# A change to a kernel

A Trainium2 kernel in raw Bass. Each change is traced through the code before it is run; then its result is given, and at the end why.

## The inputs

The reference program's inputs, by name, type and shape:

~~~text
x: float32 [6250, 128]
src: int32 [200000]
dst: int32 [200000]
L0_gnn_kernel: float32 [256, 128]
L0_gnn_bias: float32 [128]
L1_gnn_Wq: float32 [128, 128]
L1_gnn_bq: float32 [128]
L1_gnn_Wk: float32 [128, 128]
L1_gnn_bk: float32 [128]
L1_gnn_Wv: float32 [128, 128]
L1_gnn_bv: float32 [128]
L1_gnn_gamma: float32 [128]
L1_gnn_beta: float32 [128]
~~~

## The kernel

This version passes the check below. Parts that the changes do not touch are left out, as marked.

~~~python
from contextlib import ExitStack
import numpy as np
import concourse.bass as bass
from concourse import mybir
P = 128
FP32 = mybir.dt.float32
BF16 = mybir.dt.bfloat16
FP16 = mybir.dt.float16
I32 = mybir.dt.int32
ALU = mybir.AluOpType
ACT = mybir.ActivationFunctionType
AX = mybir.AxisListType
N_NODES = 6250
N_EDGES = 200000
D = 128
# ... lines 16 to 18 left out
BINS = -(-N_NODES // P)
# ... lines 20 to 25 left out
T = 122
CHUNKS = -(-COLS // T)
# ... lines 28 to 30 left out
RANK_GROUPS = -(-BINS // RB)
PB = 6
OB = 42
ROWLEN = RB * T
BIG = 32768
tiles_of = lambda k: min(T, COLS - k * T)
pieces = lambda n, m: [(a, min(a + m, n)) for a in range(0, n, m)]
G = 3
slot_tiles = lambda k: -(-(min((k + 1) * T * P, N_EDGES) - k * T * P) // P)
# ... lines 40 to 47 left out
ROW = 3 * D + 2
W0 = D + 1
PAIRS = -(-BINS // 2)
LOT = 8
LOTS = -(-BINS // LOT)
TILES = (N_EDGES + BINS * (P - 1)) // P
RUN = T * P
CAPT = -(-(N_EDGES + RUN + P) // P)
LOCAL = P * P + RUN
# ... lines 57 to 64 left out
NT = 4
NODE_STEPS = -(-BINS // NT)
class Count:
    def __init__(self, sem):
        self.sem, self.n = sem, 0
    def inc(self, ins, by=1):
        ins.then_inc(self.sem, by)
        self.n += by
        return self.n
def build(nc, x, src, dst, k0, b0, wq, bq, wk, bk, wv, bv, gamma, beta, out):
    def sb(name, shape, dt):
        return nc.sbuf_tensor(name, shape, dt).__enter__()
    def sbp(phase, name, shape, dt):
        return phase.enter_context(nc.sbuf_tensor(name, shape, dt))
    def sem(name):
        return nc.semaphore(name).__enter__()
# ... lines 81 to 88 stand in the diff
    kv_d = dram("kv_table", [NODE_SLOTS, 2 * D], FP32)
    bank = [nc.psum_tensor(f"bank{i}", [P, 512], FP32).__enter__() for i in range(8)]
    ident = sb("ident", [P, P], FP32)
    identb = sb("identb", [P, P], BF16)
    iota1 = sb("iota1", [P, P], FP32)
# ... lines 94 to 102 left out
    vT = sbp(placed, "vT", [P, CHUNKS, P], FP32)
    nat_row = sbp(placed, "nat_row", [P, TT], I32)
# ... lines 105 to 113 left out
    iota_l = sbp(sorting, "iota_l", [P, P], FP16)
# ... lines 115 to 124 left out
    s_zero = sem("s_zero")
# ... lines 126 to 128 left out
    zeros = vT[:, :, :].rearrange("p a b -> p (a b)")
    zero_h = zeros[0:2 * RANK_GROUPS, 0:ROWLEN // 2].bitcast(FP16)
    with ExitStack() as phase:
        src_i = sbp(phase, "src_i", [P, COLS], I32)
        dst_e = sbp(phase, "dst_e", [P, COLS], I32)
        tmp_i = sbp(phase, "tmp_i", [P, COLS], I32)
# ... lines 135 to 139 left out
        with nc.Block() as block:
            c_pool = Count(sem("s_const"))
            @block.sync
            def _(sp):
                sp.wait_ge(s_pad, 2)
                with nc.allow_non_contiguous_dma("the last edges, one to a partition"):
                    for a, t in ((src, src_i), (dst, dst_e)):
                        sp.dma_start(t[:, 0:FULL], a[0:FULL * P].rearrange("(p c) -> p c", c=FULL))\
                          .then_inc(s_edge, 16)
                        sp.dma_start(t[0:TAIL, FULL:FULL + 1],
                                     a[FULL * P:N_EDGES].rearrange("(p c) -> p c", c=1)).then_inc(s_edge, 16)
                sp.wait_ge(s_xpad, 1)
                head = (BINS - 1) * P
                sp.dma_start(xs0[:, 0:BINS - 1, :],
                             x[0:head, :].rearrange("(n p) f -> p n f", p=P)).then_inc(s_x, 16)
                sp.dma_start(xs0[0:LAST_NODES, BINS - 1, :], x[head:N_NODES, :]).then_inc(s_x, 16)
            @block.scalar
            def _(a):
                for i, w in enumerate((wq, wk, wv)):
                    a.dma_start(wn[:, i, :], w).then_inc(s_wl, 16)
                a.dma_start(k0_s[:, :, :], k0.rearrange("(t p) f -> p t f", p=P)).then_inc(s_wl, 16)
                a.wait_ge(s_wl, 16 * 4)
            @block.gpsimd
            def _(g):
                iota = lambda t, **k: c_pool.inc(g.iota(t, allow_small_or_imprecise_dtypes=True, **k))
                iota(iota_b[:, :, :], pattern=[[1, BINS], [0, OB]], base=0, channel_multiplier=0)
                c_pool.inc(g.memset(earlier[:, :], 1.0))
                c_pool.inc(g.memset(ident[:, :], 0.0))
                c_pool.inc(g.memset(ones_b[:, :], 1.0))
                after(g, c_pool)
                c_pool.inc(g.affine_select(out=ident[:, :], in_=ident[:, :], compare_op=ALU.not_equal,
                                           fill=1.0, base=0, pattern=[[-1, P]], channel_multiplier=1))
                c_pool.inc(g.affine_select(out=earlier[:, :], in_=earlier[:, :], compare_op=ALU.is_gt, fill=0.0,
                                           base=0, pattern=[[1, P]], channel_multiplier=-1))
                g.memset(zeros, 0.0).then_inc(s_zset, 1)
                c_pool.inc(g.memset(acc[:, :, D:W0], 1.0))
                iota(iota_l[:, :], pattern=[[1, P]], base=0, channel_multiplier=0)
                iota(iota1[:, :], pattern=[[1, P]], base=1, channel_multiplier=0)
                iota(tcol_less[:, :], pattern=[[1, 1]], base=-1, channel_multiplier=1)
                iota(tcol[:, :], pattern=[[1, 1]], base=0, channel_multiplier=1)
                after(g, c_pool)
            @block.vector
            def _(v):
                c = Count(sem("s_v1"))
                v.memset(src_i[:, FULL:COLS], PAD_SRC).then_inc(s_pad, 1)
                v.memset(dst_e[:, FULL:COLS], 0).then_inc(s_pad, 1)
                v.memset(xs0[:, BINS - 1, :], 0.0).then_inc(s_xpad, 1)
                v.wait_ge(s_edge, 64)
                v.wait_ge(s_pad, 2)
                c.inc(v.tensor_scalar(out=tmp_i[:, :], in0=src_i[:, :], scalar1=7, scalar2=None,
                                      op0=ALU.arith_shift_right))
                after(v, c)
                c.inc(v.tensor_copy(bin_b[:, :], tmp_i[:, :]))
                c.inc(v.tensor_scalar(out=src_i[:, :], in0=src_i[:, :], scalar1=P - 1, scalar2=None,
                                      op0=ALU.bitwise_and))
                after(v, c)
                c.inc(v.tensor_scalar(out=tmp_i[:, :], in0=dst_e[:, :], scalar1=10, scalar2=None,
                                      op0=ALU.arith_shift_right))
                c.inc(v.tensor_scalar(out=src_i[:, :], in0=src_i[:, :], scalar1=8.0, scalar2=8.0,
                                      op0=ALU.mult, op1=ALU.add))
                c.inc(v.tensor_scalar(out=dst_e[:, :], in0=dst_e[:, :], scalar1=1023, scalar2=None,
                                      op0=ALU.bitwise_and))
                after(v, c)
                c.inc(v.tensor_tensor(out=pcs[:, 1, :], in0=src_i[:, :], in1=tmp_i[:, :], op=ALU.add))
                c.inc(v.tensor_copy(pcs[:, 0, :], dst_e[:, :]))
                after(v, c)
    with ExitStack() as phase:
# ... lines 207 to 221 left out
        rows = sbp(phase, "rows", [2 * RANK_GROUPS, 2, RB, T], FP16)
        posg = table("posg", [RANK_GROUPS, T], FP32)
        pos = table("pos", [T], FP32)
        pos_i = table("pos_i", [T], I32)
        dig_i = table("dig_i", [3, T], I32)
        dig = table("dig", [3, T], FP16)
        oh_j = table("oh_j", [JS, T], FP16)
        oh_w = table("oh_w", [BLK, T], FP16)
        pw = table("pw", [2, BLK, T], FP16)
# ... lines 231 to 234 left out
        v_i = table("v_i", [P], I32)
        dst0 = table("dst0", [2, P], I32)
        vt_i = table("vt_i", [P], I32)
        rT = table("rT", [P], BF16)
        te_i = table("te_i", [BINS - 1], I32)
# ... lines 240 to 247 left out
        slot_f = sbp(phase, "slot_f", [1, INC], I32)
        slot_row = sbp(phase, "slot_row", [1, 2, INC], I32)
        bin0_row = sbp(phase, "bin0_row", [1, 2, INC], I32)
# ... lines 251 to 254 left out
        rest = table("rest", [4, 2, D], FP32)
        hk3 = table("hk3", [2 * LOT, ROW], BF16)
# ... lines 257 to 260 left out
        run_row = sbp(phase, "run_row", [1, 2, 2, BINS], I32)
        end_row = sbp(phase, "end_row", [1, BINS], I32)
        tl_i = table("tl_i", [BINS], I32)
# ... lines 264 to 268 left out
        bt_i = table("bt_i", [TT], I32)
# ... lines 270 to 283 left out
        s_mid = sem("s_mid")
        s_lo = sem("s_lo")
        s_hkw = sem("s_hkw")
# ... lines 287 to 313 left out
        s_a0 = sem("s_a0")
        s_btab = sem("s_btab")
        s_bw2 = sem("s_bw2")
        s_bof = sem("s_bof")
        s_bins = sem("s_bins")
# ... lines 319 to 325 stand in the diff
        steps = [(k, a, b) for k in range(CHUNKS) for a, b in pieces(tiles_of(k), PB)]
        step0 = [sum(len(pieces(tiles_of(i), PB)) for i in range(k)) for k in range(CHUNKS + 1)]
        bins_of = pieces(BINS, RB)
        share = lambda i, n: bins_of[i * RANK_GROUPS // n:(i + 1) * RANK_GROUPS // n] if i < n else []
        group0 = [sum(groups0(i) for i in range(k)) for k in range(CHUNKS + 1)]
# ... lines 331 to 344 left out
        nodes = lambda u: range(2 * u, min(2 * u + 2, BINS))
        first_ranks = [(4 + i, bins_of[a:b]) for i, (a, b) in enumerate(pieces(RANK_GROUPS, 3))]
        NEXT = 4 + len(first_ranks)
        assert NEXT + step0[1] >= PAIRS + 5
        with nc.Block() as block:
            @block.sync
            def _(sp):
                sp.wait_ge(s_zset, 1)
                for i in range(2):
# ... lines 354 to 369 stand in the diff
                    if k >= 2:
                        sp.wait_ge(s_row[k % 2], 16 * (k // 2))
                    sp.dma_start(base_d[k % 2, :, 0:BINS, 0:m].rearrange("l b t -> b l t"), hl[:, k % 2, :, 0:m])\
                      .then_inc(s_bw[k % 2], 16)
                    sp.wait_ge(s_bw[k % 2], 16 * (k // 2 + 1))
# ... lines 375 to 379 left out
                def numbers(row, top):
                    _, regs = nc.values_load_multi_w_load_instructions(
                        row, engines=[mybir.EngineType.SP], min_val=0, max_val=top,
                        skip_runtime_bounds_check_because="counts of at most N_EDGES edges, beside a bin's start")
                    return regs
                def append_runs(k):
# ... lines 386 to 399 stand in the diff
                        begin = numbers(run_row[0:1, k % 2, 0, a:b], RUN)
                        to = numbers(run_row[0:1, k % 2, 1, a:b], (BINS - 1) * CAPT * P + N_EDGES)
# ... lines 402 to 409 stand in the diff
                    if k + 2 < CHUNKS:
                        base_rows(k + 2)
                    append_runs(k)
                sp.wait_ge(s_ends, 1)
                sp.wait_ge(s_cp[(CHUNKS - 1) % 2], 16 * BINS * ((CHUNKS - 1) // 2 + 1))
                for a, b in pieces(BINS, 2 * RUN_LOT):
                    to = numbers(end_row[0:1, a:b], (BINS - 1) * CAPT * P + N_EDGES)
                    for i in range(b - a):
                        sp.dma_start(bins_d[bass.ds(to[i], P)], bins_d[BINS * CAPT * P:BINS * CAPT * P + P])\
# ... lines 419 to 423 left out
            @block.gpsimd
            def _(g):
# ... lines 426 to 428 left out
                c.inc(g.memset(hk3[:, :, 3 * D:ROW], 0.0))
# ... lines 430 to 432 left out
                c.inc(g.affine_select(out=sel[:, :, :], in_=sel[:, :, :], compare_op=ALU.not_equal,
                                      fill=128.0, base=0, pattern=[[-1, RANK_GROUPS], [0, P]],
                                      channel_multiplier=1))
                c.inc(g.memset(hk3[:, :, 3 * D:3 * D + 1], 1.0))
                after(g, c)
                c.inc(g.affine_select(out=sel[:, :, :], in_=sel[:, :, :], compare_op=ALU.not_equal,
                                      fill=1.0, base=-RANK_GROUPS, pattern=[[-1, RANK_GROUPS], [0, P]],
                                      channel_multiplier=1))
                c.inc(g.affine_select(out=rank_w[:, :], in_=earlier[:, :], compare_op=ALU.not_equal,
                                      fill=float(BIG), base=0, pattern=[[-1, P]], channel_multiplier=1))
                c.inc(g.tensor_copy(identb[:, :], ident[:, :]))
                c.inc(g.tensor_copy(tcol_b[:, :], tcol[:, :]))
                iota(bin_at[:, :], pattern=[[CAPT, BINS]], base=0, channel_multiplier=0)
# ... lines 446 to 457 stand in the diff
                    for m, (a, b) in enumerate(lots_of(k)):
                        if tile0[k] + b - 1 >= RING0:
                            g.wait_ge(s_m0, last_use(*where(tile0[k] + b - 1 - RING0)) + 1)
                        for t in range(a, b):
                            g.indirect_dma_start(out=got[:, (tile0[k] + t) % RING0, :], out_offset=None, in_=hk_d,
                                                 in_offset=bass.IndirectOffsetOnAxis(dst0[:, k % 2, t:t + 1], 0))\
                             .then_inc(s_g[(lot0[k] + m) % GSEMS], 16)
                g.wait_ge(s_zero, 16 * 5)
                g.wait_ge(s_nrow, 1)
                g.wait_ge(s_end, 16 * BINS)
# ... lines 468 to 474 stand in the diff
            def _(v):
                c = Count(sem("s_v2"))
                iota_p = bank[3][:, 0:P]
                def one_hot(o, io, numbers):
                    n, m = o.shape[1], o.shape[2]
                    return v.tensor_tensor(out=o, in0=io[:, 0:n, 0:m],
                                           in1=numbers.unsqueeze(1).to_broadcast([P, n, m]), op=ALU.is_equal)
                def bins_one_hot(k, parts=range(3)):
# ... lines 483 to 485 left out
                    for j in parts:
                        if j < len(lots):
                            a, b = lots[j]
                            o, number = oh[:, k % 2, :, a:b], bin_b[:, k * T + a:k * T + b]
                            if k < 3:
                                ins = one_hot(o, iota_b, number)
                            else:
                                shape = [P, BINS, b - a]
                                ins = v.tensor_tensor(out=o, in0=iota_p[:, 0:BINS].unsqueeze(2).to_broadcast(shape),
                                                      in1=number.unsqueeze(1).to_broadcast(shape), op=ALU.is_equal)
# ... lines 496 to 508 left out
                def bases(k):
# ... lines 510 to 514 left out
                    v.tensor_scalar(out=base_i[:, 0:m], in0=bank[2][0:BINS, 0:m], scalar1=lbs[:, k:k + 1],
                                    scalar2=None, op0=ALU.add).then_inc(s_pread, 1)
# ... lines 517 to 535 left out
                def digits(k):
# ... lines 537 to 543 left out
                    c.inc(v.tensor_scalar(out=pos_i[:, 0:m], in0=pos[:, 0:m], scalar1=float(-BIG), scalar2=None,
                                          op0=ALU.add))
# ... lines 546 to 559 left out
                    c.inc(v.tensor_tensor(
                        out=pw[:, :, :, 0:m], in0=oh_w[:, :, 0:m].unsqueeze(1).to_broadcast([P, 2, BLK, m]),
                        in1=pcs[:, :, k * T:k * T + m].unsqueeze(2).to_broadcast([P, 2, BLK, m]), op=ALU.mult))
                    after(v, c)
                def values(q):
# ... lines 565 to 572 stand in the diff
                    v.tensor_tensor(
                        out=val[:, q % 2, :, :, 0:b - a],
                        in0=pw[:, :, :, a:b].rearrange("p l w t -> p (l w) t").unsqueeze(2).to_broadcast(shape),
                        in1=oh_j[:, :, a:b].unsqueeze(1).to_broadcast(shape), op=ALU.mult).then_inc(s_val, 1)
                def slots(k):
                    v.wait_ge(s_low, k + 1)
                    after(v, c)
                    v.scalar_tensor_tensor(out=vv[:, :], in0=bank[4][:, P:2 * P], scalar=1024.0, in1=low[:, :],
                                           op0=ALU.mult, op1=ALU.add).then_inc(s_v, 1)
# ... lines 582 to 586 left out
                def incidences(k):
                    after(v, c)
                    c.inc(v.tensor_scalar(out=te_i[:, :], in0=lb[:, k, 1:BINS], scalar1=float(P - 1), scalar2=None,
                                          op0=ALU.add))
# ... lines 591 to 599 left out
                    c.inc(v.tensor_scalar(out=te[:, :], in0=te_i[:, :], scalar1=-1.0, scalar2=0.0,
                                          op0=ALU.add, op1=ALU.max))
# ... lines 602 to 605 left out
                    c.inc(v.tensor_scalar(out=at_tile[:, 0, :], in0=iota_l[0:BINS, :], scalar1=lb2[:, 0:1], scalar2=None,
                                          op0=ALU.is_equal))
                    c.inc(v.tensor_scalar(out=at_tile[:, 1, :], in0=iota_l[0:BINS, :], scalar1=lb2[:, 0:1], scalar2=None,
                                          op0=ALU.is_gt))
                    v.tensor_scalar(out=from_slot[:, :].rearrange("p (w j) -> p w j", j=JS),
                                    in0=iota_l[0:BINS, :].rearrange("p (j w) -> p w j", w=BLK), scalar1=lb2[:, 1:2],
# ... lines 612 to 617 left out
                    c.inc(v.tensor_reduce(out=cuts[:, :], in_=cmp[:, :, :], axis=AX.X, op=ALU.add))
                    after(v, c)
                    c.inc(v.tensor_scalar(out=lohi[:, :], in0=cuts[:, :], scalar1=tcol[:, 0:1], scalar2=None,
                                          op0=ALU.add))
# ... lines 622 to 625 left out
                    c.inc(v.scalar_tensor_tensor(out=pick[:, :], in0=iota_i[:, :], scalar=lohi[:, 1:2],
                                                 in1=since[:, :], op0=ALU.is_le, op1=ALU.mult))
                    after(v, c)
                def runs(k):
                    c.inc(v.tensor_tensor(out=nb[:, :], in0=lb[:, k, 1:BINS + 1], in1=lb[:, k, 0:BINS],
                                          op=ALU.subtract))
# ... lines 632 to 634 left out
                    if k == 0:
                        c.inc(v.memset(cum[:, :], 0.0))
                        c.inc(v.tensor_scalar(out=bin_at[:, :], in0=bin_at[:, :], scalar1=float(P), scalar2=None,
                                              op0=ALU.mult))
                    after(v, c)
                    v.tensor_tensor(out=run_row[:, k % 2, 1, :], in0=cum[0:1, :], in1=bin_at[0:1, :], op=ALU.add)\
                     .then_inc(s_runs, 1)
                    v.wait_ge(s_runs, k + 1)
                    c.inc(v.tensor_tensor(out=cum[:, :], in0=cum[:, :], in1=nb[:, :], op=ALU.add))
                def rows_of_slots(k):
                    v.wait_ge(s_vTs, k + 1)
                    v.wait_ge(s_bins, k + 1)
                    c.inc(v.tensor_scalar(out=binT[:, :, :].rearrange("p w j -> p (w j)"), in0=bank[2][:, 384:384 + P],
                                          scalar1=tcol_less[:, 0:1], scalar2=256.0, op0=ALU.add, op1=ALU.mult))
                    c.inc(v.tensor_copy(vt_i[:, :].rearrange("p (w j) -> p w j", j=JS),
                                        vT[:, k, :].rearrange("p (j w) -> p w j", w=BLK)))
# ... lines 651 to 655 left out
                def cut_rows(k):
                    v.wait_ge(s_x0, k + 1)
                    c.inc(v.tensor_tensor(out=negx[:, k % 2, :], in0=iota_256[:, :], in1=bank[2][:, 0:INC],
                                          op=ALU.subtract))
                    c.inc(v.tensor_scalar(out=slot_f[:, :], in0=bank[2][0:1, 192:192 + INC],
                                          scalar1=float(tile0[k] % RING0), scalar2=None, op0=ALU.add))
                    c.inc(v.tensor_tensor(out=bin0_row[:, k % 2, :], in0=iota_i[0:1, :],
                                          in1=bank[2][0:1, 192:192 + INC], op=ALU.subtract))
# ... lines 664 to 667 left out
                def add(k, g):
                    i0 = g * G
                    u = group0[k] + g
                    if i0 % REGS == 0:
                        v.wait_ge(s_rows, k + 1)
                        n = min(REGS, cuts0(k) - i0)
                        _, regs[0] = nc.values_load_multi_w_load_instructions(
# ... lines 675 to 677 left out
                    for i in range(members(k, g)):
# ... lines 679 to 681 left out
                        v.tensor_tensor(out=o, in0=o, in1=bank[5 + u % 3][:, i * W0:(i + 1) * W0], op=ALU.add)\
                         .then_inc(s_a0, 1)
                def split_rest(u):
                    m = len(nodes(u))
                    v.wait_ge(s_hi, u + 1)
                    if u >= 4:
                        v.wait_ge(s_lo, u - 3)
# ... lines 689 to 705 stand in the diff
                    v.tensor_tensor(out=end_row[:, :], in0=cum[0:1, :], in1=bin_at[0:1, :], op=ALU.add)\
                     .then_inc(s_ends, 1)
                    c.inc(v.tensor_scalar(out=tl_i[:, :], in0=cum[:, :], scalar1=float(P - 1), scalar2=None,
                                          op0=ALU.add))
                    c.inc(v.memset(ones_t[:, :], 1.0))
# ... lines 711 to 716 left out
                    c.inc(v.tensor_tensor_scan(out=tend[:, :], data0=ones_t[:, :], data1=tl[:, :], initial=0.0,
                                               op0=ALU.mult, op1=ALU.add))
                    c.inc(v.tensor_scalar(out=step_b[:, :], in0=tl[:, :], scalar1=-1.0, scalar2=float(CAPT),
                                          op0=ALU.mult, op1=ALU.add))
                    after(v, c)
                    shape = [P, TT, BINS]
                    c.inc(v.tensor_tensor(out=reach[:, :, :], in0=tile_id[:, :].unsqueeze(2).to_broadcast(shape),
                                          in1=tend[:, :].unsqueeze(1).to_broadcast(shape), op=ALU.is_ge))
                    after(v, c)
                    c.inc(v.tensor_reduce(out=bt_f[:, :], in_=reach[:, :, 0:BINS - 1], axis=AX.X, op=ALU.add))
                    after(v, c)
                    v.tensor_copy(bt_i[:, :], bt_f[:, :]).then_inc(s_btab, 1)
                    c.inc(v.tensor_tensor(out=reach[:, :, :], in0=reach[:, :, :],
                                          in1=step_b[:, :].unsqueeze(1).to_broadcast(shape), op=ALU.mult))
                    after(v, c)
                    c.inc(v.tensor_reduce(out=moved[:, :], in_=reach[:, :, :], axis=AX.X, op=ALU.add))
                    after(v, c)
                    v.tensor_tensor(out=nat_row[:, :], in0=moved[:, :], in1=tile_id[:, :], op=ALU.add)\
                     .then_inc(s_nrow, 1)
                def normalise():
# ... lines 737 to 743 left out
                    v.tensor_scalar(out=rstd[:, :], in0=mv[:, :, 1], scalar1=1e-5, scalar2=None, op0=ALU.add)\
                     .then_inc(s_var0, 1)
                def scale():
# ... lines 747 to 749 left out
                    v.scalar_tensor_tensor(out=nbias[:, :], in0=mv[:, :, 0], scalar=-1.0, in1=rstd[:, :],
                                           op0=ALU.mult, op1=ALU.mult).then_inc(s_ln0, 1)
# ... lines 752 to 783 left out
                for k in range(1, CHUNKS + 1):
                    n = len(pieces(tiles_of(k), PB)) if k < CHUNKS else 0
                    for g in range(turn_groups(k)):
                        if g < groups0(k - 1):
                            add(k - 1, g)
# ... lines 789 to 815 left out
            def _(t):
# ... lines 817 to 874 left out
                def cut(k):
                    t.wait_ge(s_inc, k + 1)
                    t.matmul(bank[2][:, 0:INC], binT[:, :, :].rearrange("p w j -> p (w j)"), pick[:, :],
                             start=True, stop=False)
                    t.matmul(bank[2][:, 0:INC], rT[:, :], pick[:, :], start=False, stop=True)
                    t.matmul(bank[2][0:1, 192:192 + INC], tcol_b[:, :], pick[:, :], start=True, stop=True)\
                     .then_inc(s_x0, 1)
                regs = {}
                def sums(k, g):
                    i0 = g * G
                    u = group0[k] + g
                    if i0 % REGS == 0:
                        t.wait_ge(s_rows, k + 1)
                        n = min(REGS, cuts0(k) - i0)
                        _, regs[0] = nc.values_load_multi_w_load_instructions(
# ... lines 890 to 907 left out
                def pair(u):
                    if u < PAIRS:
# ... lines 910 to 912 left out
                        for i in range(len(nodes(u))):
                            ins = t.transpose(bank[5 + u % 2 * 2][:, i * P:(i + 1) * P], hn[:, u % 2, i, :], ident[:, :])
                        ins.then_inc(s_tr0, 1)
                    if 0 <= u - 1 < PAIRS:
                        t.wait_ge(s_hT0, u)
                        t.wait_ge(s_hi, u - 1)
                        for i in range(len(nodes(u - 1))):
# ... lines 920 to 940 left out
                cut(0)
# ... lines 942 to 948 left out
                for k in range(1, CHUNKS + 1):
                    n = len(pieces(tiles_of(k), PB)) if k < CHUNKS else 0
                    for g in range(turn_groups(k)):
# ... lines 952 to 967 left out
                        if n and g == stage_at(n, 2):
                            cut(k)
            @block.scalar
            def _(a):
# ... lines 972 to 976 left out
                def low_half(k):
                    a.wait_ge(s_plc, step0[k + 1])
                    a.wait_ge(s_v, k)
                    a.activation(low[:, :], bank[4][:, 0:P], ACT.Copy).then_inc(s_low, 1)
                def keep(k):
                    a.wait_ge(s_vt, k + 1)
                    if k == 0:
                        a.wait_ge(s_zero, 16 * 5)
                    a.activation(vT[:, k, :].rearrange("p (j w) -> p w j", w=BLK),
                                 bank[2][:, 256:256 + P].rearrange("p (w j) -> p w j", j=JS), ACT.Copy).then_inc(s_vTs, 1)
                def hot(k, g):
                    u = group0[k] + g
                    if g == 0:
                        a.wait_ge(s_rows, k + 1)
                    if u >= 2:
# ... lines 992 to 1002 left out
                def pair(u):
                    if u < PAIRS:
                        if u >= 2:
                            a.wait_ge(s_tr0, u - 1)
                        for i, n in enumerate(nodes(u)):
# ... lines 1008 to 1010 left out
                    if 0 <= u - 1 < PAIRS:
                        w = u - 1
                        m = len(nodes(w))
# ... lines 1014 to 1019 left out
                    if 0 <= u - 2 < PAIRS:
                        w = u - 2
                        m = len(nodes(w))
                        hk = bank[6][:, 0:m * D].rearrange("p (a b) -> p a b", b=D)
                        a.wait_ge(s_hk, w + 1)
                        if 2 * w % LOT == 0 and 2 * w >= 2 * LOT:
                            a.wait_ge(s_hkw, 16 * (2 * w // LOT - 1))
                        a.activation(acc[:, 2 * w:2 * w + m, 0:D], hk, ACT.Copy, scale=2.0)
                        a.activation(hk3[:, 2 * w % (2 * LOT):2 * w % (2 * LOT) + m, 0:D], hk, ACT.Copy)\
                         .then_inc(s_hi, 1)
                    if 0 <= u - 4 < PAIRS:
                        w = u - 4
                        m = len(nodes(w))
                        a.wait_ge(s_rest, w + 1)
                        a.activation(hk3[:, 2 * w % (2 * LOT):2 * w % (2 * LOT) + m, D:2 * D],
                                     rest[:, w % 4, 0:m, :], ACT.Copy).then_inc(s_mid, 1)
                a.activation(bank[3][:, 0:P], iota_l[:, :], ACT.Copy).then_inc(s_num, 1)
# ... lines 1037 to 1062 left out
    xs = sb("xs", [P, BINS, D], FP32)
    hs = sb("hs", [P, BINS, D], FP32)
    bqkv = sb("bqkv", [P, 3, D], FP32)
    gam = sb("gam", [P, D], FP32)
    bet = sb("bet", [P, D], FP32)
    bin_row = sb("bin_row", [1, SLOT_TILES], I32)
    layer1 = ExitStack()
    q3 = sbp(layer1, "q3", [P, BINS, 3 * D], BF16)
    dst_i = sbp(layer1, "dst_i", [P, SLOT_TILES], I32)
    r1 = sbp(layer1, "r1", [P, SLOT_TILES], FP32)
    nat = vT
    nt = lambda k: min(NT, BINS - k * NT)
    cut = lambda k: slice(k * NT, k * NT + nt(k))
    with ExitStack() as phase:
# ... lines 1077 to 1082 left out
        n_i = sbp(phase, "n_i", [P, 4 * P], I32)
# ... lines 1084 to 1112 left out
        with nc.Block() as block:
            @block.vector
            def _(v):
                c = Count(sem("s_v4"))
                def update(k):
# ... lines 1118 to 1135 left out
                    v.tensor_scalar(out=rstd[:, cut(k)], in0=mv[:, cut(k), 1], scalar1=1e-5, scalar2=None,
                                    op0=ALU.add).then_inc(s_var1, 1)
                def scale(k):
# ... lines 1139 to 1141 left out
                    v.scalar_tensor_tensor(out=nbias[:, cut(k)], in0=mv[:, cut(k), 0], scalar=-1.0,
                                           in1=rstd[:, cut(k)], op0=ALU.mult, op1=ALU.mult).then_inc(s_ln1, 1)
# ... lines 1144 to 1171 left out
                v.memset(xs[:, BINS - 1, :], 0.0).then_inc(s_xpad2, 1)
# ... lines 1173 to 1183 left out
            def _(g):
                c = Count(sem("s_gmid"))
                def clear(k):
                    g.wait_ge(s_x1, k + 1)
                    c.inc(g.memset(acc[:, cut(k), 0:D], 0.0))
                    c.inc(g.memset(acc[:, cut(k), D:W], 1e-8))
                def plus_beta(k):
                    if k == 0:
                        g.wait_ge(s_wl2, 16 * 6)
                    g.wait_ge(s_h1, k + 1)
                    c.inc(g.tensor_tensor(out=xs[:, cut(k), :], in0=xs[:, cut(k), :],
                                          in1=bet[:, :].unsqueeze(1).to_broadcast([P, nt(k), D]), op=ALU.add))
                def take_rest(k):
                    g.wait_ge(s_qhi, k + 1)
                    g.tensor_tensor(out=left[:, k % 2, 0:nt(k), :], in0=qkv[:, k % 4, 0:nt(k), 0:D],
                                    in1=q3[:, cut(k), 0:D], op=ALU.subtract).then_inc(s_left, 1)
                def take_low(k):
                    g.wait_ge(s_qmid, k + 1)
                    c.inc(g.tensor_tensor(out=q3[:, cut(k), 2 * D:3 * D], in0=left[:, k % 2, 0:nt(k), :],
                                          in1=q3[:, cut(k), D:2 * D], op=ALU.subtract))
                for k in range(NODE_STEPS + 5):
                    for lag, stage in ((0, clear), (5, take_low), (4, take_rest), (3, plus_beta)):
                        if 0 <= k - lag < NODE_STEPS:
                            stage(k - lag)
                after(g, c)
            @block.tensor
            def _(t):
# ... lines 1211 to 1257 left out
            def _(a):
                def first(k):
                    m = nt(k)
                    for i, (p, q) in enumerate(x_pieces):
                        if k == p:
                            a.wait_ge(s_x2[i], 16 if q < NODE_STEPS else 32)
# ... lines 1264 to 1271 left out
                def root(k):
                    a.wait_ge(s_var1, k + 1)
                    a.activation(rstd[:, cut(k)], rstd[:, cut(k)], ACT.Sqrt).then_inc(s_root1, 1)
# ... lines 1275 to 1286 left out
                def high(k):
                    a.wait_ge(s_qkv, k * NT + nt(k))
                    a.activation(q3[:, cut(k), 0:D], qkv[:, k % 4, 0:nt(k), 0:D], ACT.Copy).then_inc(s_qhi, 1)
# ... lines 1290 to 1298 left out
            def _(sp):
                head = (BINS - 1) * P
                whole = x[0:head, :].rearrange("(n p) f -> p n f", p=P)
                for i, (p, q) in enumerate(x_pieces):
                    n0, n1 = p * NT, min(q * NT, BINS - 1)
                    sp.dma_start(xs[:, n0:n1, :], whole[:, n0:n1, :]).then_inc(s_x2[i], 16)
                    if i == 0:
                        sp.dma_start(b0_r[:, :], b0.rearrange("(a n) -> a n", a=1)).then_inc(s_wl2, 16)
                        for t, b in ((bqkv[:, 0, :], bq), (bqkv[:, 1, :], bk), (bqkv[:, 2, :], bv),
                                     (gam[:, :], gamma), (bet[:, :], beta)):
                            sp.dma_start(t, b.rearrange("(a n) -> a n", a=1).to_broadcast([P, D]))\
                              .then_inc(s_wl2, 16)
                sp.wait_ge(s_xpad2, 1)
                sp.dma_start(xs[0:LAST_NODES, BINS - 1, :], x[head:N_NODES, :]).then_inc(s_x2[-1], 16)
                sp.dma_start(bin_row[:, :], bin_d.rearrange("(a n) -> a n", a=1)).then_inc(s_bin, 16)
                kv_view = kv_d.rearrange("(n p) f -> p n f", p=P)
                for k in range(NODE_STEPS):
                    sp.wait_ge(s_qkv, k * NT + nt(k))
                    sp.dma_start(kv_view[:, cut(k), :], qkv[:, k % 4, 0:nt(k), D:3 * D])\
                      .then_inc(s_kvw[k % 4], 16)
                sp.wait_ge(s_bin, 16)
                for i in range(4):
                    sp.wait_ge(s_kvw[i], 16 * len(range(i, NODE_STEPS, 4)))
    by_head = lambda t: t.rearrange("p n (h d) -> p n h d", d=HEAD_DIM)
    with ExitStack() as phase:
# ... lines 1324 to 1344 left out
        with nc.Block() as block:
            @block.gpsimd
            def _(g):
                for u in range(GROUPS):
                    r = u % RING1
                    if u >= RING1:
                        g.wait_ge(s_wgh, u - RING1 + 1)
                    for i in range(G):
                        t = u * G + i
                        g.indirect_dma_start(out=kv[:, r, i, :], out_offset=None, in_=kv_d,
                                             in_offset=bass.IndirectOffsetOnAxis(dst_i[:, t:t + 1], 0))\
                         .then_inc(s_gk[r], 16)
            @block.vector
            def _(v):
# ... lines 1359 to 1368 left out
                def product(u):
                    v.wait_ge(s_q, u + 1)
                    v.wait_ge(s_gk[u % RING1], 16 * G * (u // RING1 + 1))
                    v.tensor_tensor(out=prod[:, u % 2, :, :],
                                    in0=bank[2 + u % 2][:, 0:G * D].rearrange("p (g f) -> p g f", f=D),
                                    in1=kv[:, u % RING1, :, 0:D], op=ALU.mult).then_inc(s_prod, 1)
# ... lines 1375 to 1385 left out
                def weigh(u):
# ... lines 1387 to 1389 left out
                    v.tensor_tensor(out=by_head(wv_s[:, u % 2, :, 0:D]),
                                    in0=by_head(kv[:, u % RING1, :, D:2 * D]),
                                    in1=weight.unsqueeze(3).to_broadcast([P, G, HEADS, HEAD_DIM]),
                                    op=ALU.mult).then_inc(s_wgh, 1)
                regs = {}
                def add(u, i):
# ... lines 1396 to 1429 left out
            def _(a):
                a.activation(bank[7][:, 0:P], iota1[:, :], ACT.Copy).then_inc(s_i1, 1)
                def widen(u):
                    a.wait_ge(s_o1, u + 1)
                    if u >= 4:
                        a.wait_ge(s_s, u - 3)
                    a.activation(oh_f[:, u % 4, :, :], oh1[:, u % 4, :, :], ACT.Copy).then_inc(s_of, 1)
                def evict(u):
                    a.wait_ge(s_tt, u + 1)
                    if u >= 2:
                        a.wait_ge(s_q, u - 1)
                    a.activation(ohT[:, u % 2, :], bank[u % 2][:, :].bitcast(BF16)[:, 0:G * P], ACT.Copy)\
                     .then_inc(s_oT, 1)
                def expo(u):
                    a.wait_ge(s_att, u + 1)
                    if u >= 1:
                        a.wait_ge(s_wgh, u)
                    if u >= 2:
                        a.wait_ge(s_s, u - 1)
                    a.activation(wv_s[:, u % 2, :, D:W], att[:, u % 2, :, :], ACT.Exp,
                                 scale=float(HEAD_DIM) ** -0.5)
                    a.activation(weight, att[:, u % 2, :, :], ACT.Exp, scale=float(HEAD_DIM) ** -0.5)\
                     .then_inc(s_exp, 1)
                for u in range(2):
                    widen(u)
                    evict(u)
                for u in range(GROUPS):
                    if u + 2 < GROUPS:
                        widen(u + 2)
                        evict(u + 2)
                    expo(u)
            @block.tensor
            def _(t):
# ... lines 1463 to 1471 left out
                def queries(u):
                    s = u * G
                    if s % REGS == 0:
                        n = min(REGS, GROUPS * G - s)
                        _, regs[0] = nc.values_load_multi_w_load_instructions(
# ... lines 1477 to 1507 left out
    with ExitStack() as phase:
        o1 = sbp(phase, "o1", [P, BINS, D], FP32)
        rw = sbp(phase, "rw", [P, BINS, HEADS], FP32)
        s_ln2 = sem("s_ln2")
        s_z = sem("s_z")
        s_var2 = sem("s_var2")
        s_root2 = sem("s_root2")
        s_fin = sem("s_fin")
        s_out = sem("s_out")
        with nc.Block() as block:
            @block.scalar
            def _(a):
                def root(k):
                    a.wait_ge(s_var2, k + 1)
                    a.activation(rstd[:, cut(k)], rstd[:, cut(k)], ACT.Sqrt).then_inc(s_root2, 1)
                def normal(k):
                    a.wait_ge(s_ln2, k + 1)
                    for n in range(k * NT, k * NT + nt(k)):
                        ins = a.activation(o1[:, n, :], o1[:, n, :], ACT.Identity, scale=rstd[:, n:n + 1],
                                           bias=nbias[:, n:n + 1])
                    ins.then_inc(s_z, 1)
                for k in range(NODE_STEPS + 1):
                    if k < NODE_STEPS:
                        root(k)
                    if k:
                        normal(k - 1)
            @block.vector
            def _(v):
                c = Count(sem("s_v6"))
                def mean(k):
                    m = nt(k)
                    c.inc(v.tensor_tensor(out=by_head(o1[:, cut(k), :]), in0=by_head(acc[:, cut(k), 0:D]),
                                          in1=rw[:, cut(k), :].unsqueeze(3).to_broadcast([P, m, HEADS, HEAD_DIM]),
                                          op=ALU.mult))
                    after(v, c)
                    c.inc(v.tensor_tensor(out=o1[:, cut(k), :], in0=o1[:, cut(k), :], in1=hs[:, cut(k), :],
                                          op=ALU.add))
                    after(v, c)
                    for n in range(k * NT, k * NT + m):
                        c.inc(v.bn_stats(out=stats[:, n, :], in_=o1[:, n, :]))
                    after(v, c)
                    for n in range(k * NT, k * NT + m):
                        c.inc(v.bn_aggr(out=mv[:, n, :], in_=stats[:, n, :]))
                    after(v, c)
                    v.tensor_scalar(out=rstd[:, cut(k)], in0=mv[:, cut(k), 1], scalar1=1e-6, scalar2=None,
                                    op0=ALU.add).then_inc(s_var2, 1)
                def scale(k):
                    v.wait_ge(s_root2, k + 1)
                    c.inc(v.reciprocal(out=rstd[:, cut(k)], in_=rstd[:, cut(k)]))
# ... lines 1557 to 1578 stand in the diff
                for k in range(NODE_STEPS):
                    sp.wait_ge(s_fin, k + 1)
                    if k < NODE_STEPS - 1:
                        sp.dma_start(body[:, cut(k), :], o1[:, cut(k), :]).then_inc(s_out, 16)
                sp.dma_start(out[(BINS - 1) * P:N_NODES, :], o1[0:LAST_NODES, BINS - 1, :]).then_inc(s_out, 16)
                sp.wait_ge(s_out, 16 * NODE_STEPS)
# ... lines 1585 to 1599 left out
~~~

## The check

Each version is built for the chip and then run in the instruction-level simulator with its race detector on. The run must end, and the outputs must be finite and agree with the reference within bounds. A version can fail by a data race, a semaphore race, a deadlock, NaN or inf, wrong values, a read of memory that it has not written, or a refusal by the build. The simulator fills memory that was never written with NaN and refuses most reads of bytes that still belong to an earlier tile. The race detector takes semaphore waits and drains, with what follows from them, as order. Queue order serves between TensorE's matmuls and transposes, except in the row-tile case below; on another engine it does not order a compute instruction's write after an earlier compute instruction's read, whatever the distance. It also counts as data races, when nothing orders them, two engines on one PSUM bank and 32-partition quadrant, reads included; two matmuls from different row tiles of one tiling mode into one bank and quadrant; and two Pool instructions in which different Q7 cores both read or both write the same 16 partitions, the cores being counted from each operand's start partition. A wait on an engine's compute instruction covers its earlier compute instructions. Most reads of SBUF or PSUM bytes last written under another tensor's name are refused, padding included.

## Change 1, to the kernel above

~~~diff
--- before.py
+++ after.py
@@ -81,8 +81,8 @@
     def after(v, c, n=None):
         v.wait_ge(c.sem, c.n if n is None else n)
     dram = lambda name, shape, dt: nc.dram_tensor(name, shape, dt, kind="Internal").ap()
-    local_d = dram("sorted_chunk", [2, LOCAL], FP32)
-    bins_d = dram("slots_by_bin", [(BINS * CAPT + P) * P], FP32)
+    local_d = dram("sorted_chunk", [2, LOCAL], I32)
+    bins_d = dram("slots_by_bin", [(BINS * CAPT + P) * P], I32)
     base_d = dram("tile_bases", [2, 2, RANK_GROUPS * RB, T], FP16)
     bin_d = dram("bin_of_tile", [SLOT_TILES], I32)
     hk_d = dram("hk_table", [NODE_SLOTS, ROW], BF16)
@@ -319,7 +319,6 @@
         s_runs = sem("s_runs")
         s_loc = [sem(f"s_loc{i}") for i in range(2)]
         s_cp = [sem(f"s_cp{i}") for i in range(2)]
-        s_fill = [sem(f"s_fill{i}") for i in range(2)]
         s_ends = sem("s_ends")
         s_end = sem("s_end")
         s_nrow = sem("s_nrow")
@@ -354,16 +353,11 @@
                     sp.dma_start(base_d[i, :, :, :].rearrange("l (g b) t -> (l g) (b t)", b=RB), zero_h)\
                       .then_inc(s_zero, 16)
                 for i in range(2):
-                    sp.dma_start(local_d[i, P * P:LOCAL].rearrange("(p c) -> p c", c=P), zeros[0:T, 0:P])\
+                    sp.dma_start(local_d[i, P * P:LOCAL].rearrange("(p c) -> p c", c=P), zeros[0:T, 0:P].bitcast(I32))\
                       .then_inc(s_zero, 16)
                 slots_at = bins_d.rearrange("(r c) -> r c", c=P)
-                sp.dma_start(slots_at[BINS * CAPT:BINS * CAPT + P, :], zeros[:, 0:P]).then_inc(s_zero, 16)
+                sp.dma_start(slots_at[BINS * CAPT:BINS * CAPT + P, :], zeros[:, 0:P].bitcast(I32)).then_inc(s_zero, 16)
                 sp.wait_ge(s_zero, 16 * 5)
-                def fill(j):
-                    a, b = j * RUN, min((j + 1) * RUN, CAPT * P)
-                    sp.dma_start(bins_d[0:BINS * CAPT * P].rearrange("(b c) -> b c", b=BINS)[:, a:b],
-                                 local_d[0:1, P * P:P * P + b - a].to_broadcast([BINS, b - a]))\
-                      .then_inc(s_fill[j % 2], 16)
                 def base_rows(k):
                     m = tiles_of(k)
                     sp.wait_ge(s_base, k + 1)
@@ -386,14 +380,11 @@
                     sp.wait_ge(s_vTs, k + 1)
                     if k >= 2:
                         sp.wait_ge(s_cp[k % 2], 16 * BINS * (k // 2))
-                    sp.dma_start(local_d[k % 2, 0:P * P].rearrange("(p c) -> p c", c=P), vT[:, k, :])\
+                    sp.dma_start(local_d[k % 2, 0:P * P].rearrange("(p c) -> p c", c=P),
+                                 vT[:, k, :].bitcast(I32))\
                       .then_inc(s_loc[k % 2], 16)
                     sp.wait_ge(s_loc[k % 2], 16 * (k // 2 + 1))
                     sp.wait_ge(s_runs, k + 1)
-                    for j in (k, k + 1):
-                        sp.wait_ge(s_fill[j % 2], 16 * (j // 2 + 1))
-                    if (k + 2) * RUN < CAPT * P:
-                        fill(k + 2)
                     if k:
                         sp.wait_ge(s_cp[(k - 1) % 2], 16 * BINS * ((k - 1) // 2 + 1))
                     for a, b in pieces(BINS, RUN_LOT):
@@ -402,8 +393,6 @@
                         for i in range(b - a):
                             sp.dma_start(bins_d[bass.ds(to[i], RUN)], local_d[k % 2, bass.ds(begin[i], RUN)])\
                               .then_inc(s_cp[k % 2], 16)
-                fill(0)
-                fill(1)
                 base_rows(0)
                 base_rows(1)
                 for k in range(CHUNKS):
@@ -446,12 +435,22 @@
                 iota(tile_id[:, :], pattern=[[P, TT]], base=0, channel_multiplier=1)
                 after(g, c)
                 g.sem_inc(s_more, 1)
+                def split_low(u):
+                    m = len(nodes(u))
+                    s = slice(2 * u % (2 * LOT), 2 * u % (2 * LOT) + m)
+                    g.wait_ge(s_mid, u + 1)
+                    g.tensor_tensor(out=hk3[:, s, 2 * D:3 * D], in0=rest[:, u % 4, 0:m, :], in1=hk3[:, s, D:2 * D],
+                                    op=ALU.subtract).then_inc(s_lo, 1)
                 hk_view = hk_d.rearrange("(n p) f -> p n f", p=P)
-                for m in range(LOTS):
-                    n0, n1 = m * LOT, min((m + 1) * LOT, BINS)
-                    g.wait_ge(s_lo, -(-n1 // 2))
-                    g.dma_start(hk_view[:, n0:n1, :], hk3[:, m % 2 * LOT:m % 2 * LOT + n1 - n0, :])\
-                     .then_inc(s_hkw, 16)
+                for u in range(PAIRS):
+                    split_low(u)
+                    n1 = min(2 * (u + 1), BINS)
+                    if n1 % LOT == 0 or n1 == BINS:
+                        n0 = (n1 - 1) // LOT * LOT
+                        m = n0 // LOT
+                        g.wait_ge(s_lo, u + 1)
+                        g.dma_start(hk_view[:, n0:n1, :], hk3[:, m % 2 * LOT:m % 2 * LOT + n1 - n0, :])\
+                         .then_inc(s_hkw, 16)
                 g.wait_ge(s_hkw, 16 * LOTS)
                 for k in range(CHUNKS):
                     g.wait_ge(s_dst, k + 1)
@@ -468,7 +467,8 @@
                 g.wait_ge(s_inc, CHUNKS)
                 for i, (a, b) in enumerate(quads):
                     for j in range(a, b):
-                        g.indirect_dma_start(out=vT[:, j, :], out_offset=None, in_=bins_d.rearrange("(r c) -> r c", c=P),
+                        g.indirect_dma_start(out=vT[:, j, :].bitcast(I32), out_offset=None,
+                                             in_=bins_d.rearrange("(r c) -> r c", c=P),
                                              in_offset=bass.IndirectOffsetOnAxis(nat_row[:, j:j + 1], 0))\
                          .then_inc(s_nat[i], 16)
             @block.vector
@@ -565,8 +565,9 @@
                     k, a, b = steps[q]
                     if q >= 2:
                         v.wait_ge(s_plc, q - 1)
+                    lanes = iota_p if k else iota_l[:, :]
                     v.tensor_tensor(out=oh_t[:, q % 2, 0:b - a, :],
-                                    in0=iota_p.unsqueeze(1).to_broadcast([P, b - a, P]),
+                                    in0=lanes.unsqueeze(1).to_broadcast([P, b - a, P]),
                                     in1=dig[:, 0, a:b].unsqueeze(2).to_broadcast([P, b - a, P]),
                                     op=ALU.is_equal).then_inc(s_val, 1)
                     shape = [P, 2 * BLK, JS, b - a]
@@ -689,17 +690,9 @@
                     v.scalar_tensor_tensor(out=rest[:, u % 4, 0:m, :], in0=acc[:, 2 * u:2 * u + m, 0:D], scalar=0.5,
                                            in1=hk3[:, 2 * u % (2 * LOT):2 * u % (2 * LOT) + m, 0:D],
                                            op0=ALU.mult, op1=ALU.subtract).then_inc(s_rest, 1)
-                def split_low(u):
-                    m = len(nodes(u))
-                    s = slice(2 * u % (2 * LOT), 2 * u % (2 * LOT) + m)
-                    v.wait_ge(s_mid, u + 1)
-                    v.tensor_tensor(out=hk3[:, s, 2 * D:3 * D], in0=rest[:, u % 4, 0:m, :], in1=hk3[:, s, D:2 * D],
-                                    op=ALU.subtract).then_inc(s_lo, 1)
                 def pair(u):
                     if 0 <= u - 3 < PAIRS:
                         split_rest(u - 3)
-                    if 0 <= u - 5 < PAIRS:
-                        split_low(u - 5)
                 def bin_tables():
                     v.wait_ge(s_rank, RANK_GROUPS * CHUNKS)
                     after(v, c)
@@ -1557,22 +1550,24 @@
                     after(v, c)
                     v.scalar_tensor_tensor(out=nbias[:, cut(k)], in0=mv[:, cut(k), 0], scalar=-1.0,
                                            in1=rstd[:, cut(k)], op0=ALU.mult, op1=ALU.mult).then_inc(s_ln2, 1)
-                def finish(k):
-                    v.wait_ge(s_z, k + 1)
-                    c.inc(v.tensor_tensor(out=o1[:, cut(k), :], in0=o1[:, cut(k), :],
-                                          in1=gam[:, :].unsqueeze(1).to_broadcast([P, nt(k), D]), op=ALU.mult))
-                    after(v, c)
-                    v.tensor_tensor(out=o1[:, cut(k), :], in0=o1[:, cut(k), :], in1=xs[:, cut(k), :],
-                                    op=ALU.add).then_inc(s_fin, 1)
                 c.inc(v.reciprocal(out=rw[:, :, :], in_=acc[:, :, D:W]))
                 after(v, c)
-                for k in range(NODE_STEPS + 2):
+                for k in range(NODE_STEPS + 1):
                     if k < NODE_STEPS:
                         mean(k)
-                    if 0 <= k - 1 < NODE_STEPS:
+                    if k:
                         scale(k - 1)
-                    if k >= 2:
-                        finish(k - 2)
+            @block.gpsimd
+            def _(g):
+                s_gm = sem("s_gm")
+                for k in range(NODE_STEPS):
+                    g.wait_ge(s_z, k + 1)
+                    g.tensor_tensor(out=o1[:, cut(k), :], in0=o1[:, cut(k), :],
+                                    in1=gam[:, :].unsqueeze(1).to_broadcast([P, nt(k), D]), op=ALU.mult)\
+                     .then_inc(s_gm, 1)
+                    g.wait_ge(s_gm, k + 1)
+                    g.tensor_tensor(out=o1[:, cut(k), :], in0=o1[:, cut(k), :], in1=xs[:, cut(k), :],
+                                    op=ALU.add).then_inc(s_fin, 1)
             @block.sync
             def _(sp):
                 body = out[0:(BINS - 1) * P, :].rearrange("(n p) f -> p n f", p=P)
~~~

### Trace

1. The hunks, in order.
- H1: `local_d` and `bins_d` change from FP32 to I32, with the same shapes.
- H2: the semaphores `s_fill` are removed.
- H3: the zero DMAs into the `local_d` tails and the last 128 rows of `bins_d` get `.bitcast(I32)`. `fill(j)` is removed.
- H4: in `append_runs`, the source `vT[:, k, :]` is bitcast, and the waits on `s_fill` and `fill(k + 2)` are removed.
- H5: `fill(0)` and `fill(1)` are removed.
- H6: `split_low` appears on GpSimd (`hk3`, `rest`, `s_mid`, `s_lo`), interleaved with the `hk_d` stores (`s_hkw`).
- H7: the final gather writes `vT[:, j, :].bitcast(I32)`.
- H8: `values` reads `iota_l` for k = 0 and `iota_p` (bank 3) otherwise.
- H9: `split_low` leaves VectorE.
- H10: `finish` moves to GpSimd with the new `s_gm` (`o1`, `gam`, `xs`, `s_z`, `s_fin`).

2. Sizes. BINS = 49, PAIRS = 25, LOTS = 7, RUN = 15616. CAPT = ceil(215744/128) = 1686, so a bin region holds 215808 elements. TILES = 206223 // 128 = 1611. CHUNKS is 13, taking COLS as 1564 (its line is left out).

3. H1, H3, H4, H7: dtypes. Every DMA now has I32 on both sides, so the SP queue issues no cast. The element size stays at 4 bytes and the tensor names are unchanged. Zero bits read as 0 in both types. Closed.

4. H2 to H5: waits that go with `fill`. `fill` read `local_d[0, P*P:...]` and wrote all of `bins_d[0:BINS*CAPT*P]`. The `s_fill` waits ordered only those writes before the run copies.
- The run copies of chunk k still wait on `s_cp[(k - 1) % 2]`, and the `local_d` write waits on `s_loc`.
- Inside chunk k, bin b writes [b·215808 + cum, + 15616). With cum ≤ 200000, the end is at most 215616, below 215808, so the bins stay disjoint.
- No ordering is lost.

5. Which bytes of `bins_d` are still written? Bin b is written from offset 0 up to cum before the last chunk plus RUN. The end DMA then puts 128 zeros at `end_row`, taken from the zeroed rows at `BINS * CAPT`. An average bin holds about 4082 edges, so about 19,400 of its 215808 elements are written. The rest is now never written.

6. Do the run copies read unwritten bytes? They read `local_d[k % 2, ds(begin, RUN)]` with begin ≤ RUN. The end is at most 31232, below LOCAL = 32000. The first 16384 elements come from `vT[:, k, :]` and the tail from the zero DMAs counted in `sp.wait_ge(s_zero, 16 * 5)`. All of it is written.

7. Which rows does the gather fetch? `nat_row = moved + tile_id`, where `moved` sums `step_b = CAPT - tl` over the bins with `tile_id >= tend`.
- For a tile in bin b, the row is b·CAPT + (tile − tend[b−1]), which is below b·CAPT + tl[b]. Its elements lie below ceil(cum/128)·128 ≤ cum + 127, and the runs plus the 128 end zeros cover them.
- For a tile at or past `tend[48]`, the reduction runs over all 49 bins, so the row is 49·CAPT + (tile − total tiles).
- Total tiles is at least 1563. With TT = 13 the largest id is 1663, giving an offset of at most 100, below 128. TT is left out. These rows were zeroed in H3 and were never covered by `fill`.
- An empty bin is skipped, since its `tend` equals the previous one.
- Every fetched row is written.

8. Is the whole tensor touched? The gather names `in_=bins_d.rearrange(...)` whole, while most of it is unwritten. Only the indexed rows are moved, and step 7 shows them written. The change to I32 takes the unwritten NaN pattern out of a float type. How a whole-tensor view of an indirect source is judged, the Trainium skill does not say. This stays an open risk and is not a shown fault.

9. H6: legality. `hk3` and `rest` are SBUF, with no PSUM operand. All three operands start at partition 0, so each Q7 core keeps its own 16 partitions. The form matches `take_low`: FP32 minus BF16 into BF16 on GpSimd.

10. H6: data order.
- `split_low(u)` reads `hk3[:, s, D:2D]` after `s_mid ≥ u + 1`. It reads `rest[u % 4]`, and ScalarE waited `s_rest ≥ w + 1` before raising `s_mid`.
- Reuse of `rest` is guarded by `v.wait_ge(s_lo, u - 3)`. For u = 4 this waits for 1, which is `split_low(0)`. `s_lo` now has one incrementing engine, GpSimd.
- ScalarE's earlier read of `rest[(u−4) % 4]` is covered through `s_mid` and then `s_lo`.

11. H6: lot stores. They fire at u = 3 (n1 = 8, m = 0, wait 4), u = 7 (m = 1, wait 8), on to u = 23 (m = 5), and u = 24 (n1 = 49, n0 = 48, m = 6, slot 0, wait 25). That makes 7 stores, matching `16 * LOTS` = 112, with the same `s_lo` values as the old `-(-n1 // 2)`.
- Slot reuse: `split_low(8)` overwrites slots 0–1, which lot 0's store read. ScalarE at w = 8 waits `s_hkw ≥ 16` before `s_hi`, then `s_rest`, `s_mid` and `split_low(8)` follow. Ordered.

12. Can lot 1's increments meet the wait `s_hkw ≥ 16`? ScalarE at its `pair(10)` handles w = 8, and only there raises `s_mid` to 7. Lot 1 needs `s_mid ≥ 8`, raised in `pair(11)`, after the wait. So only lot 0 is in flight at that wait.
- At w = 12, lot 2 needs `s_mid ≥ 12`, from `pair(15)`, after the wait in `pair(14)`.
- Lot 6 needs `s_mid ≥ 25`, and lot 5 has no wait between. The only later wait is the total, 112. Closed.

13. Deadlock? Lot 0 needs `s_mid ≥ 4`, from ScalarE `pair(7)`, which needs `s_rest ≥ 4`. That is `split_rest(3)`, which has no `s_lo` wait. `split_rest(7)` needs `s_lo ≥ 4`, which GpSimd gives after `pair(7)`. `g.sem_inc(s_more, 1)` stands before the loop, and GpSimd waits in it only on `s_mid` and on its own `s_lo`. No cycle.

14. H9: neighbours on VectorE. The wait `s_mid ≥ u + 1` leaves VectorE. It told VectorE about ScalarE's progress, and `split_rest` keeps its own `s_hi` and `s_lo` waits. The `s_lo` wait still carries `s_mid ≥ u − 3`. The schedule in lines 752 to 783 is left out.

15. H8. `iota_l` is FP16 with values 0..127, written in block 1 under `after(g, c_pool)`, and `incidences` already reads it. The shape [128, 128] equals that of `iota_p`. The read leaves bank 3 for k = 0, which removes PSUM accesses. Where VectorE waits on `s_num` before k = 1 is left out.

16. H10, run by hand.
- k = 0 waits `s_z ≥ 1`, multiplies nodes 0–3, waits `s_gm ≥ 1`, adds `xs` and raises `s_fin` to 1.
- k = 12 covers node 48 and brings `s_fin` to 13.
- `s_z` follows `s_ln2`, `s_root2` and `s_var2`, so VectorE's accesses to `o1[cut(k)]` are complete. Slices of different k are disjoint.
- VectorE's loop 0..13 still runs `scale(12)`. The stores wait on `s_fin`, and the operands are SBUF from partition 0.

17. Weighing. No printed line yields a race, a cycle or an unwritten read. The riskiest new access is the gather from the now mostly unwritten `bins_d`. It is closed by the runs, the end DMA `bins_d[bass.ds(to[i], P)]` and the zeroed rows at `BINS * CAPT`, which cover every fetched row, and the wait `g.wait_ge(s_end, 16 * BINS)`. The forecast is a pass, with an unwritten read as the first alternative.

Verdict before the run: it passes the check (chance of passing: 66 in 100).

### Result

The version passed the check. It also gave the right result on a Trainium2 chip.

## Why change 1 passed

A near version read memory that it had not written, or went out of bounds:

~~~text
RuntimeError: Attempt to read data for DRAM tensor sorted_chunk accessed memory that's partially uninitialized
~~~

From that version to this one:

~~~diff
--- before.py
+++ after.py
@@ -353,7 +353,10 @@
                     sp.dma_start(base_d[i, :, :, :].rearrange("l (g b) t -> (l g) (b t)", b=RB), zero_h)\
                       .then_inc(s_zero, 16)
+                for i in range(2):
+                    sp.dma_start(local_d[i, P * P:LOCAL].rearrange("(p c) -> p c", c=P), zeros[0:T, 0:P].bitcast(I32))\
+                      .then_inc(s_zero, 16)
                 slots_at = bins_d.rearrange("(r c) -> r c", c=P)
                 sp.dma_start(slots_at[BINS * CAPT:BINS * CAPT + P, :], zeros[:, 0:P].bitcast(I32)).then_inc(s_zero, 16)
-                sp.wait_ge(s_zero, 16 * 3)
+                sp.wait_ge(s_zero, 16 * 5)
                 def base_rows(k):
                     m = tiles_of(k)
@@ -459,5 +462,5 @@
                                                  in_offset=bass.IndirectOffsetOnAxis(dst0[:, k % 2, t:t + 1], 0))\
                              .then_inc(s_g[(lot0[k] + m) % GSEMS], 16)
-                g.wait_ge(s_zero, 16 * 3)
+                g.wait_ge(s_zero, 16 * 5)
                 g.wait_ge(s_nrow, 1)
                 g.wait_ge(s_end, 16 * BINS)
@@ -972,5 +975,5 @@
                     a.wait_ge(s_vt, k + 1)
                     if k == 0:
-                        a.wait_ge(s_zero, 16 * 3)
+                        a.wait_ge(s_zero, 16 * 5)
                     a.activation(vT[:, k, :].rearrange("p (j w) -> p w j", w=BLK),
                                  bank[2][:, 256:256 + P].rearrange("p (w j) -> p w j", j=JS), ACT.Copy).then_inc(s_vTs, 1)
~~~

With `fill` gone, the weak point is any DRAM read of fixed length over bytes that nothing wrote. The rule comes from the check and the message: most reads of memory never written are refused, among them this read of `sorted_chunk`.

The run copies always move RUN = 15616 elements, `local_d[k % 2, bass.ds(begin[i], RUN)]`, with `begin` bounded by `RUN`. They can reach 31232 elements, while the store from `vT[:, k, :]` covers only the first `P * P` = 16384. A bin that begins past element 768 runs into the tail. The two DMAs into `local_d[i, P * P:LOCAL]` from `zeros[0:T, 0:P].bitcast(I32)` write those 122 × 128 = 15616 elements, and `sp.wait_ge(s_zero, 16 * 5)` holds the copies until all five zero DMAs have landed.

The near version lacks these two DMAs and waits for `16 * 3`. Its message names `sorted_chunk`, which is `local_d`, as partially uninitialized. The message names no instruction; with `fill` gone, the run copies are the only printed reads of `local_d`. The tail of `local_d[0]` also fed `fill`, but both tails are still needed without it. No chip run of the near version is shown; there the surplus elements are likely overwritten by later runs or the end zeros, or never gathered.

For `bins_d`, the gather fetches only rows that the runs, `bins_d[bass.ds(to[i], P)]` and the zeroed rows at `BINS * CAPT` cover, after `g.wait_ge(s_end, 16 * BINS)`.

The trace in hindsight. No step's conclusion is found false, but step 4 words one order wrongly: the `local_d` write waits on `s_vTs` and `s_cp[k % 2]` and raises `s_loc`, and it is the run copies that come after the wait on `s_loc`. Steps 6 and 7 decided it: step 6 closed the `local_d` tail that the near version lost, step 7 the gathered rows. Step 17 ranked the gather as the riskiest access, while the only failing run shown lies in step 6's tail. The result settles step 8: the gather's whole-tensor view of the mostly unwritten I32 `bins_d` is accepted. It also settles the doubts of steps 14 and 15 for this check. Steps 2 (COLS), 7 (TT = 13), 14 (the VectorE schedule) and 15 (the `s_num` wait) rested on left-out lines.

To carry over. When a fill of a DRAM scratch tensor is removed, list every remaining read of it and of the fill's source, fixed-length dynamic copies included, and check that the furthest offset plus length falls on bytes that a waited-for DMA wrote.
